# A change to a kernel

A Trainium2 kernel in Tile. Each change is traced through the code before it is run; then its result is given, and at the end why.

## The inputs

The reference program's inputs, by name, type and shape:

~~~text
x: float32 [64, 32, 256]
itok_B_1_198: int32 [64]
itok_B_0_7: int32 [64]
itok_B_0_6: int32 [64]
itok_B_0_15: int32 [64]
L0_cond_weights: float32 [200, 32, 32]
L0_attn_Wq: float32 [2048, 256]
L0_attn_Wk: float32 [2048, 256]
L0_attn_Wv: float32 [2048, 256]
L0_attn_Wg: float32 [2048, 256]
L0_attn_Wo: float32 [256, 2048]
L0_attn_Ws1: float32 [16, 256]
L0_attn_Ws2: float32 [1024, 16]
L0_attn_bs2: float32 [1024]
L0_attn_g_norm_weight: float32 [128]
L0_cond2_Wg: float32 [256, 1024]
L0_cond2_Wu: float32 [256, 1024]
L0_cond2_Wd: float32 [1024, 256]
L0_cond2_Ag: float32 [8, 256, 16]
L0_cond2_Bg: float32 [8, 16, 1024]
L0_cond2_Au: float32 [8, 256, 16]
L0_cond2_Bu: float32 [8, 16, 1024]
L0_cond2_Ad: float32 [8, 1024, 16]
L0_cond2_Bd: float32 [8, 16, 256]
L0_ffn_w1: float32 [682, 256]
L0_ffn_w3: float32 [682, 256]
L0_ffn_w2: float32 [256, 682]
L1_cond_W: float32 [256, 256]
L1_cond_A: float32 [8, 16, 256]
L1_cond_Bm: float32 [8, 256, 16]
L1_cond_scalings: float32 [8]
L1_attn_W_qkv: float32 [256, 768]
L1_attn_b_qkv: float32 [768]
L1_attn_W_dense: float32 [256, 256]
L1_attn_b_dense: float32 [256]
L1_cond2_W: float32 [16, 256, 256]
L1_cond2_b: float32 [16, 256]
L1_ffn_w_gate_up: float32 [1408, 256]
L1_ffn_w_down: float32 [256, 704]
~~~

## The kernel

This version passes the check below. Parts that the changes do not touch are left out, as marked.

~~~python
from contextlib import ExitStack
import numpy as np
import concourse.bass as bass
import concourse.tile as tile
from concourse import mybir
from concourse._compat import with_exitstack
F32 = mybir.dt.float32
I32 = mybir.dt.int32
AF = mybir.ActivationFunctionType
ALU = mybir.AluOpType
AX = mybir.AxisListType
P = 128
B = 64
T = 32
D = 256
NG = 16
ROUND = 12582912.0
_CONST = {}
_NCONST = 0
for _name, _n in (
    ("ident", 128), ("pair", 64), ("cos", 32), ("sin", 32), ("cos4", 4),
    ("sin4", 4), ("causal", 32), ("blk4", 4), ("blk8", 8), ("quad", 4), ("p_mod32", 1), ("p", 1), ("p_mod16", 1),
    ("row16", 1), ("head2", 2), ("out_row", 1),
):
    _CONST[_name] = (_NCONST, _NCONST + _n)
    _NCONST += _n
_IDX = {"cond_tok": (0, 16), "lora": (16, 80), "lora2": (80, 144), "expert": (144, 208), "expert_tok": (208, 224)}
_NIDX = 224
def _constants():
# ... lines 30 to 32 left out
    def put(name, a):
        lo, hi = _CONST[name]
        c[:, lo:hi] = np.asarray(a, f).reshape(P, hi - lo)
    same = p[:, None] // T == p[None, :] // T
    tri = (same & (p[:, None] <= p[None, :])).astype(f)
# ... lines 38 to 49 left out
    put("causal", np.where(np.arange(T)[None, :] > (p % T)[:, None], f(-1e30), f(0)))
    put("blk4", (p[:, None] // T == np.arange(4)[None, :]))
    put("blk8", (p[:, None] // 16 == np.arange(8)[None, :]))
    put("quad", (p[:, None] // 16 % 4 == np.arange(4)[None, :]))
# ... lines 54 to 56 left out
    put("out_row", p // 32 * 256 + p // 16 % 2 * 128 + p % 16)
    put("row16", p % 32 == 16)
    put("head2", (p[:, None] // 16 % 2 == np.arange(2)[None, :]))
    return c
@with_exitstack
def mk_kernel(
    ctx: ExitStack,
    tc: tile.TileContext,
    x_in, consts, idxs, condw, wqT, wkT, wvT, wgT, woT, ws1T, ws2T, gnw,
    cg, cu, cd, ag, bg, au, bu, ad, bd,
    f1T, f3T, f2T,
# ... lines 68 to 71 left out
):
    nc = tc.nc
    MULT, ADD, SUB, MAX, MIN = ALU.mult, ALU.add, ALU.subtract, ALU.max, ALU.min
    ctx.enter_context(tc.manual_schedule())
    keep = ctx.enter_context(tc.tile_pool(name="keep", bufs=1))
    psum = ctx.enter_context(tc.tile_pool(name="psum", bufs=8, space=bass.MemoryType.PSUM))
    def bank():
        return psum.tile([P, 512], F32, tag="ps", name="ps")
    ct = keep.tile([P, _NCONST], F32, tag="ct", name="ct")
    it = keep.tile([P, _NIDX], I32, tag="it", name="it")
    nc.sync.dma_start(out=it, in_=idxs)
    nc.sync.dma_start(out=ct, in_=consts)
    def const(name):
        lo, hi = _CONST[name]
        return ct[:, lo:hi]
    ident = const("ident")
    xq = [keep.tile([P, 2, D], F32, tag=f"x{q}", name=f"x{q}") for q in range(8)]
    def load_x(first, last):
        for q in range(first, last):
            nc.sync.dma_start(
                out=xq[q], in_=x_in[q * 256 : (q + 1) * 256, :].rearrange("(g p) f -> p g f", p=P)
            )
    load_x(0, 2)
    xg = [xq[g // 2][:, g % 2, :] for g in range(NG)]
    itf = keep.tile([P, _NIDX], F32, tag="itf", name="itf")
    def idx(name, of=itf):
        lo, hi = _IDX[name]
        return of[:, lo:hi]
    cidx = keep.tile([P, NG], I32, tag="cidx", name="cidx")
    nc.vector.tensor_copy(idx("cond_tok"), idx("cond_tok", it))
    nc.vector.tensor_scalar(cidx, idx("cond_tok"), 32.0, const("p_mod32"), MULT, ADD)
    scal = keep.tile([P, 1], F32, tag="scal", name="scal")
    gnwt = keep.tile([P, 1], F32, tag="gnwt", name="gnwt")
    ones = keep.tile([P, P], F32, tag="ones", name="ones")
    mhalf = keep.tile([P, 8], F32, tag="mhalf", name="mhalf")
    eidx = keep.tile([P, B], I32, tag="eidx", name="eidx")
    aidx = keep.tile([P, B], I32, tag="aidx", name="aidx")
    bidx = keep.tile([P, B], I32, tag="bidx", name="bidx")
    didx = keep.tile([P, NG], I32, tag="didx", name="didx")
    didf = keep.tile([P, NG], F32, tag="didf", name="didf")
    lidx = keep.tile([P, 8], I32, tag="lidx", name="lidx")
    lidf = keep.tile([P, 8], F32, tag="lidf", name="lidf")
    fold = keep.tile([P, P], F32, tag="fold", name="fold")
    def small_tables():
        rest = slice(_IDX["lora"][0], _NIDX)
        nc.vector.tensor_copy(itf[:, rest], it[:, rest])
        nc.vector.tensor_scalar(eidx, idx("expert"), 128.0, const("p"), MULT, ADD)
        nc.vector.tensor_scalar(aidx, idx("lora"), 128.0, const("p"), MULT, ADD)
        nc.vector.tensor_scalar(bidx, idx("lora"), 16.0, const("out_row"), MULT, ADD)
        folded = idx("expert")[:, :32]
        nc.vector.tensor_reduce(folded, ident.rearrange("p (r c) -> p c r", r=4), AX.X, ADD)
        nc.vector.tensor_copy(
            fold.rearrange("p (r c) -> p r c", r=4), folded.unsqueeze(1).to_broadcast([P, 4, 32])
        )
        own = idx("lora").rearrange("p (g b) -> p g b", b=4)
        of_group = keep.tile([P, NG, 4], F32, tag="m6", name="of_group")
        nc.vector.tensor_tensor(of_group, own, const("blk4").unsqueeze(1).to_broadcast([P, NG, 4]), MULT)
        nc.vector.tensor_reduce(didf, of_group, AX.X, ADD)
        nc.vector.tensor_scalar(didx, didf, 16.0, const("p_mod16"), MULT, ADD)
        nc.vector.tensor_scalar(idx("lora2", it), idx("lora2"), 128.0, const("p"), MULT, ADD)
        of_chunk = keep.tile([P, 8, 8], F32, tag="m6", name="of_chunk")
        nc.vector.tensor_tensor(
            of_chunk, idx("lora2").rearrange("p (c b) -> p c b", b=8),
            const("blk8").unsqueeze(1).to_broadcast([P, 8, 8]), MULT,
        )
        nc.vector.tensor_reduce(lidf, of_chunk, AX.X, ADD)
        nc.vector.tensor_scalar(lidx, lidf, 16.0, const("p_mod16"), MULT, ADD)
    slots = ctx.enter_context(tc.tile_pool(name="slots", bufs=10))
    def slot(name, shape):
        return slots.tile(shape, F32, tag="slot", name=name)
    kept = ctx.enter_context(tc.tile_pool(name="kept", bufs=1))
    f1 = kept.tile([P, 2, 768], F32, tag="f1", name="f1")
    f3 = kept.tile([P, 2, 768], F32, tag="f3", name="f3")
    f2w = kept.tile([P, 6, D], F32, tag="f2w", name="f2w")
    f13 = kept.tile([P, 2, P], F32, tag="f13", name="f13")
    guT = kept.tile([P, 2, 1408], F32, tag="guT", name="guT")
    dnT = kept.tile([P, 6, D], F32, tag="dnT", name="dnT")
    def largest(s, r, v):
        nc.vector.tensor_reduce(s, v, AX.X, MAX, apply_absolute_value=True)
        nc.vector.tensor_scalar(s, s, 1.0 / 127.0, 1e-8, MULT, MAX)
        nc.vector.reciprocal(r, s)
    def rounded(v, s, r):
        nc.vector.tensor_scalar(v, v, r, ROUND, MULT, ADD)
        nc.vector.tensor_scalar(v, v, ROUND, 127.0, SUB, MIN)
        nc.vector.tensor_scalar(v, v, -127.0, s, MAX, MULT)
    def prepare(pool):
        for t, src in ((f1, f1T), (f3, f3T), (f2w, f2T)):
            nc.scalar.dma_start(out=t, in_=src.rearrange("(c p) f -> p c f", p=P))
        nc.gpsimd.memset(dnT[:64, 5, :], 0.0)
        rows = [(wgu[k * P : (k + 1) * P, :], D) for k in range(11)]
        rows += [(wdown[k * P : (k + 1) * P, :], 704) for k in range(2)]
        tiles = {}
        def load_row(k):
            if k < len(rows):
                src, n = rows[k]
                t = pool.tile([P, n], F32, tag=f"row{n}", name=f"row{n}", bufs=2 if n == D else 1)
                nc.scalar.dma_start(out=t, in_=src)
                tiles[k] = t
        for t in (f1, f3, f2w):
            flat = t.rearrange("p c f -> p (c f)")
            part = pool.tile([P, 1], F32, tag="part", name="part")
# ... lines 173 to 177 left out
            s = pool.tile([P, 1], F32, tag="tsc", name="tsc")
            nc.vector.tensor_scalar(s, ps[:, :1], 1.0 / (682 * 256), None, MULT)
            r = pool.tile([P, 1], F32, tag="trc", name="trc")
# ... lines 181 to 192 left out
        for k, (_, n) in enumerate(rows):
            t = tiles.pop(k)
            s = pool.tile([P, 1], F32, tag="qs", name="qs")
            r = pool.tile([P, 1], F32, tag="qr", name="qr")
# ... lines 197 to 217 left out
            if k != 10:
                load_row(k + 2 if k < 10 else k + 1)
    def load(to, src):
        nc.sync.dma_start(out=to, in_=src)
        return to
# ... lines 223 to 245 left out
    dram = ctx.enter_context(tc.tile_pool(name="dram", bufs=1, space=bass.MemoryType.DRAM))
    alora = dram.tile([8 * P, 192], F32, tag="alora", name="alora")
    blora = dram.tile([8 * P, 2 * P], F32, tag="blora", name="blora")
    alin = dram.tile([8 * P, 32], F32, tag="alin", name="alin")
    blin = dram.tile([P, D], F32, tag="blin", name="blin")
    own_in = dram.tile([8 * P, D], F32, tag="own_in", name="own_in")
    own_out = dram.tile([8 * P, D], F32, tag="own_out", name="own_out")
    def tabulate():
        def ways_in(table, src, lo, rows):
            to = table.rearrange("(a p) v -> p a v", p=P)
            with nc.allow_non_contiguous_dma(reason="ranks of an adapter"):
                nc.sync.dma_start(
                    out=to[:, :, lo : lo + 16], in_=src[rows, :].rearrange("p (a i) -> p a i", i=16)
                )
        def every_other(k):
            return slice(k, D, 2)
# ... lines 262 to 264 left out
        def staged():
            return first.tile([P, D], F32, tag="sg", name="staged", bufs=2)
# ... lines 267 to 286 left out
        for i, src in enumerate((ag, au)):
# ... lines 288 to 302 left out
    first = ctx.enter_context(tc.tile_pool(name="first", bufs=1))
    chunks = [{} for _ in range(8)]
    def two(ap):
        return ap.rearrange("p (g f) -> p g f", g=2)
    def turned(of, name, pool, bufs=None, groups=(0, 1), to=None):
        ps = bank()
        for gi in groups:
            for c in range(2):
                nc.tensor.transpose(
                    ps[:, c * 256 + gi * P : c * 256 + (gi + 1) * P], of(gi, c), ident
                )
        t = pool.tile([P, 2, 256], F32, tag=name, name=name, bufs=bufs) if to is None else to
        cols = slice(groups[0] * P, (groups[-1] + 1) * P)
        nc.scalar.copy(t[:, :, cols], ps.rearrange("p (c t) -> p c t", c=2)[:, :, cols])
        return t
    def of_batch(m, ch):
        return m[:, ch * 8 : ch * 8 + 8].unsqueeze(2).to_broadcast([P, 8, T])
    def by_batch(ap):
        return ap.rearrange("p (b t) -> p b t", t=T)
    def tokens_in(ch):
        c = chunks[ch]
        third = ch % 3 == 2
        c["xT"] = turned(
            lambda gi, k: xq[ch][:, gi, :].rearrange("p (i two) -> p two i", two=2)[:, k, :],
            "xT3" if third else "xT", w if third else first, 1 if third else 2,
        )
    def tokens_back(ch):
        ps = bank()
        for gi in range(2):
            for k in range(2):
                nc.tensor.transpose(
                    ps[:, gi * 256 + k * P : gi * 256 + (k + 1) * P],
                    chunks[ch]["xT"][:, k, gi * P : (gi + 1) * P], ident,
                )
        nc.scalar.copy(
            xq[ch].rearrange("p g (i two) -> p g two i", two=2), ps.rearrange("p (g two i) -> p g two i", g=2, two=2)
        )
    def gather(to, table, at, held):
        if held:
            row = first.tile([P, 1], I32, tag="at", name="at", bufs=16)
            nc.vector.tensor_copy(row, at)
            at = row
        nc.gpsimd.indirect_dma_start(
            out=to, out_offset=None, in_=table, in_offset=bass.IndirectOffsetOnAxis(ap=at, axis=0)
        )
    def way_in(b):
        return mlp["ag", b // 4][:, b % 4 * 192 : (b % 4 + 1) * 192]
    def fetch_in(ch, b, held=True):
        gather(way_in(b), alora, aidx[:, ch * 8 + b : ch * 8 + b + 1], held)
    def way_out(b):
        return mlp["bx", b // 4][:, b % 4 * 256 : (b % 4 + 1) * 256]
    def fetch_out(ch, b, held=True):
        gather(way_out(b), blora, bidx[:, ch * 8 + b : ch * 8 + b + 1], held)
    def fetch_down(ch, gi, held=True):
        g = ch * 2 + gi
        gather(bdt[:, gi, :], bd, didx[:, g : g + 1], held)
    def fetch_linear(ch):
        rows = slice(ch * P, (ch + 1) * P)
        load(mlp["la"].rearrange("p j c i -> p (j c i)"), own_in[rows, :])
        load(mlp["lbt"], own_out[rows, :])
    def adapters_in(ch):
        c = chunks[ch]
        ps = bank()
        for gi in range(2):
# ... lines 367 to 374 left out
        c["u1"] = u1 = first.tile([P, 2, 4, T], F32, tag="sg", name="u1", bufs=2)
# ... lines 376 to 379 left out
    def adapters_spread(ch):
        c = chunks[ch]
        ps = bank()
# ... lines 383 to 385 left out
        u = first.tile([P, 2, 256], F32, tag="u", name="u")
# ... lines 387 to 391 left out
        c["hT"] = first.tile([P, 8, 256], F32, tag="hT", name="hT")
    def gate_up(ch, k):
        c = chunks[ch]
        part = slice(k % 4 * P, (k % 4 + 1) * P)
        ps = bank()
        c["gu", k] = ps
        for i, name in enumerate(("cgt", "cut")):
            for j in range(2):
                nc.tensor.matmul(
                    ps[:, i * 256 : (i + 1) * 256], lhsT=mlp[name, k // 4][:, j, part],
                    rhs=c["xT"][:, j, :], start=(i == 0 and j == 0), stop=False,
                )
    def gate_up_adapters(ch, g):
        c = chunks[ch]
        banks = [c.pop(("gu", 4 * g + r)) for r in range(4)]
# ... lines 407 to 415 left out
        for b, ps in enumerate(banks):
            sg = first.tile([P, 256], F32, tag="sg", name="sg", bufs=2)
            nc.scalar.activation(sg, ps[:, :256], AF.Silu)
            nc.vector.tensor_tensor(c["hT"][:, 4 * g + b, :], ps[:, 256:], sg, MULT)
    def down_adapters(ch):
        c = chunks[ch]
        ps = bank()
        for gi in range(2):
# ... lines 424 to 434 left out
    def down(ch):
        c = chunks[ch]
        ps = bank()
# ... lines 438 to 449 left out
        yT = big.tile([P, 2, 256], F32, tag="yT", name="yT")
        nc.scalar.copy(yT.rearrange("p c t -> p (c t)"), ps)
        c["yT"] = yT
        c["gT"] = first.tile([P, 8, 256], F32, tag="hT", name="gT")
        nc.gpsimd.memset(c["gT"][64:, 5, :], 0.0)
    def ffn_up(ch, k):
        c = chunks[ch]
        yT, gT = c["yT"], c["gT"]
        ps = bank()
        sg = first.tile([P, 256], F32, tag="sg", name="sg", bufs=2)
# ... lines 460 to 475 left out
    def ffn_down(ch):
        c = chunks[ch]
        ps = bank()
        for k in range(6):
            for i in range(2):
                nc.tensor.matmul(
                    ps[:, i * 256 : (i + 1) * 256], lhsT=f2w[:, k, i::2], rhs=c["gT"][:, k, :],
                    start=(k == 0 and i == 0), stop=(k == 5 and i == 1),
                )
        x = c["xT"].rearrange("p c t -> p (c t)")
        nc.vector.tensor_tensor(x, ps, x, ADD)
    def linear_adapters(ch):
        c = chunks[ch]
        ps = bank()
# ... lines 490 to 495 left out
        xa = big.tile([P, 2, 2, T], F32, tag="xa", name="xa")
        nc.vector.tensor_tensor(
            xa, ps[:, :64].rearrange("p (b t) -> p b t", b=2).unsqueeze(1).to_broadcast([P, 2, 2, T]),
            const("quad").rearrange("p (a b) -> p a b", a=2).unsqueeze(3).to_broadcast([P, 2, 2, T]), MULT,
        )
        c["xa"] = xa
    def linear(ch):
        c = chunks[ch]
        banks = [bank(), bank()]
        for gi in range(2):
# ... lines 506 to 511 left out
        for i in range(2):
            for gi in range(2):
                rows = slice(64 * gi, 64 * gi + 64)
                nc.tensor.matmul(
                    banks[gi][:, i * P : (i + 1) * P], lhsT=mlp["lbt"][rows, i * P : (i + 1) * P],
                    rhs=c["xa"][rows, :, :, :].rearrange("p a b t -> p (a b t)"), start=False, stop=(i == 1),
                )
        eT = big.tile([P, 2, 256], F32, tag="eT", name="eT", bufs=2)
        for gi in range(2):
            nc.scalar.copy(
                eT[:, :, gi * P : (gi + 1) * P], banks[gi][:, :256].rearrange("p (c t) -> p c t", c=2)
            )
        c["eT"] = eT
    with ExitStack() as s1:
        p1 = s1.enter_context(tc.tile_pool(name="p1", bufs=1))
        work = s1.enter_context(tc.tile_pool(name="work", bufs=2))
        preparing = prepare(s1.enter_context(tc.tile_pool(name="rows", bufs=2)))
        weights = {}
        def load_weights(hq, names=("wq", "wk", "wv", "wg", "wo")):
            got = weights.setdefault(hq, [])
            for name, src in (("wq", wqT), ("wk", wkT), ("wv", wvT), ("wg", wgT)):
                if name not in names:
                    continue
                t = slot(name, [P, 2, 512])
                cols = slice(hq * 512, (hq + 1) * 512)
                if name in ("wv", "wg"):
                    nc.sync.dma_start(out=t, in_=src[:, cols].rearrange("(c p) f -> p c f", p=P))
                else:
                    for c in range(2):
                        halves = src[c * P : (c + 1) * P, cols].rearrange(
                            "p (h half r) -> p half h r", h=4, half=2
                        )
                        for half in range(2):
                            nc.sync.dma_start(
                                out=t[:, c, half * 256 : (half + 1) * 256].rearrange(
                                    "p (h r) -> p h r", h=4
                                ),
                                in_=halves[:, half, :, :],
                            )
                got.append(t)
            if "wo" in names:
                t = slot("wo", [P, 4, D])
                nc.sync.dma_start(
                    out=t, in_=woT[hq * 512 : (hq + 1) * 512, :].rearrange("(h p) m -> p h m", p=P)
                )
                got.append(t)
        def scale_wo(hq):
            t = weights[hq][4]
            nc.vector.tensor_scalar(t, t, gnwt, None, MULT)
        ws1c = p1.tile([P, 2, 16], F32, tag="ws1c", name="ws1c")
        nc.sync.dma_start(out=ws1c, in_=ws1T.rearrange("(c p) r -> p c r", p=P))
        load_weights(0, ("wq", "wk"))
        ws2 = p1.tile([P, 1024], F32, tag="ws2", name="ws2")
        for i in range(4):
            nc.sync.dma_start(out=ws2[32 * i : 32 * i + 17, :], in_=ws2T)
        load_x(2, 4)
        load_weights(0, ("wv", "wg"))
        load_x(4, 8)
        nc.sync.dma_start(out=gnwt, in_=gnw)
        load_weights(0, ("wo",))
        nc.sync.dma_start(out=scal, in_=lscal)
        load_weights(1)
        ws1 = p1.tile([P, 2, 4, 32], F32, tag="ws1", name="ws1")
        nc.vector.memset(ws1, 0.0)
        cwt = p1.tile([P, NG, T], F32, tag="cwt", name="cwt")
        def gather_cond(q):
            for g in range(q * 4, q * 4 + 4):
                nc.gpsimd.indirect_dma_start(
                    out=cwt[:, g, :], out_offset=None, in_=condw,
                    in_offset=bass.IndirectOffsetOnAxis(ap=cidx[:, g : g + 1], axis=0),
                )
        hsT = [p1.tile([P, 2, 512], F32, tag=f"hsT{q}", name=f"hsT{q}") for q in range(4)]
        def condition(q):
            banks = [bank(), bank()]
            for gi in range(4):
                g = q * 4 + gi
                w4 = work.tile([P, 4, T], F32, tag="w4", name="w4")
                nc.vector.tensor_tensor(
                    w4,
                    cwt[:, g, :].unsqueeze(1).to_broadcast([P, 4, T]),
                    const("blk4").unsqueeze(2).to_broadcast([P, 4, T]),
                    MULT,
                )
                for c in range(2):
                    nc.tensor.matmul(
                        banks[c][:, gi * P : (gi + 1) * P],
                        lhsT=xg[g][:, c * P : (c + 1) * P],
                        rhs=w4.rearrange("p a b -> p (a b)"),
                        start=True, stop=True,
                    )
            for c in range(2):
                nc.scalar.copy(hsT[q][:, c, :], banks[c])
        rT = [p1.tile([P, 512], F32, tag=f"rT{q}", name=f"rT{q}") for q in range(4)]
        def low_rank(q):
            ps = bank()
            for c in range(2):
                nc.tensor.matmul(
                    ps, lhsT=ws1[:, c, :, :].rearrange("p i r -> p (i r)"), rhs=hsT[q][:, c, :],
                    start=(c == 0), stop=(c == 1),
                )
            nc.scalar.activation(rT[q], ps, AF.Identity, bias=const("row16"))
        gather_cond(0)
        gather_cond(1)
        nc.gpsimd.memset(mhalf, -0.5)
        nc.gpsimd.memset(ones, 1.0)
        condition(0)
        for i in range(4):
            nc.vector.tensor_copy(ws1[:, :, i, :16], ws1c)
        low_rank(0)
        cosb = const("cos").unsqueeze(1).to_broadcast([P, 16, T])
        sinb = const("sin").unsqueeze(1).to_broadcast([P, 16, T])
        steps = [(hq, q) for hq in range(4) for q in range(8)]
        state = [{} for _ in steps]
        def at(i):
            hq, q = steps[i]
            return hq, q, weights[hq], hsT[q // 2], (q % 2) * 256, state[i]
        def project_qk(i, which, pr):
            hq, q, w, hs, lo, s = at(i)
            wt = w[0 if which == "q" else 1]
            ps = bank()
            for half in range(2):
                for c in range(2):
                    nc.tensor.matmul(
                        ps[:, half * 256 : (half + 1) * 256],
                        lhsT=wt[:, c, half * 256 + pr * P : half * 256 + (pr + 1) * P],
                        rhs=hs[:, c, lo : lo + 256], start=(c == 0), stop=(c == 1),
                    )
            a = work.tile([P, 2, 256], F32, tag="ra", name="ra")
            b = work.tile([P, 2, 256], F32, tag="rb", name="rb")
            def by_t(ap):
                return ap.rearrange("p (b t) -> p b t", t=T)
            nc.vector.tensor_tensor(by_t(a.rearrange("p h t -> p (h t)")), by_t(ps), cosb, MULT)
            nc.vector.tensor_tensor(by_t(b.rearrange("p h t -> p (h t)")), by_t(ps), sinb, MULT)
            t = work.tile([P, 2, 256], F32, tag=f"{which}T", name=f"{which}T", bufs=2)
            nc.gpsimd.tensor_tensor(t[:, 0, :], a[:, 0, :], b[:, 1, :], SUB)
            nc.gpsimd.tensor_tensor(t[:, 1, :], a[:, 1, :], b[:, 0, :], ADD)
            s[which, pr] = t
        def by_parity(ap):
            return ap.rearrange("p (r e d) -> p r e d", r=2, e=2)
        def project_vg(i, which):
            hq, q, w, hs, lo, s = at(i)
            wt = w[2 if which == "v" else 3]
            for gi in range(2):
                ps = bank()
                for c in range(2):
                    nc.tensor.matmul(
                        ps, lhsT=hs[:, c, lo + gi * P : lo + (gi + 1) * P], rhs=wt[:, c, :],
                        start=(c == 0), stop=(c == 1),
                    )
                t = work.tile([P, 512], F32, tag=which, name=which, bufs=2)
                if which == "v":
                    nc.scalar.copy(t, ps)
                else:
                    to, of = by_parity(t), by_parity(ps)
                    nc.scalar.activation(to[:, :, 0, :], of[:, :, 0, :], AF.Silu)
                    for half in range(2):
                        here, there = slice(half * 64, half * 64 + 64), slice(64 - half * 64, P - half * 64)
                        nc.scalar.activation(to[here, :, 1, :], of[there, :, 1, :], AF.Silu)
                s[which, gi] = t
        E32 = float(np.exp(np.float32(32.0)))
        def slots_exp(i):
            hq, q, w, hs, lo, s = at(i)
            r = rT[q // 2]
            es = work.tile([P, 4, 256], F32, tag="es", name="es")
            banks = [bank() for _ in range(4)]
            for j in range(4):
                rows = slice(32 * j, 32 * j + 17)
                if j < 2:
                    l, m = r[rows, lo + j * P : lo + (j + 1) * P], ws2[rows, hq * 256 : (hq + 1) * 256]
                else:
                    c0 = hq * 256 + (j - 2) * P
                    l, m = ws2[rows, c0 : c0 + P], r[rows, lo : lo + 256]
                nc.tensor.matmul(banks[j][:, :256], lhsT=l, rhs=m, start=True, stop=True)
            for j in range(4):
                nc.scalar.activation(es[:, j, :], banks[j][:, :256], AF.Exp)
            s["es"] = es
        def slots_clip(i):
            flat = state[i]["es"].rearrange("p k m -> p (k m)")
            nc.vector.tensor_scalar(flat, flat, E32, 1.0 / E32, MIN, MAX)
        def quarters(product):
            for e in range(2):
                for at in range(2):
                    out = at ^ e
                    product(e, slice(64 * at, 64 * at + 64), slice(64 * out, 64 * out + 64))
        def cumsum(i):
            s = state[i]
            banks = [bank(), bank()]
            for gi in range(2):
                def product(e, rows, out):
                    nc.tensor.matmul(
                        banks[e][out, gi * P : (gi + 1) * P].rearrange("p (r m) -> p r m", r=2),
                        lhsT=const("pair")[rows, :],
                        rhs=by_parity(s["es"][:, gi, :])[rows, :, e, :], start=True, stop=True,
                    )
                quarters(product)
            t = work.tile([P, 2, 256], F32, tag="enz", name="enz")
# ... lines 708 to 710 left out
        def scores(i):
# ... lines 712 to 726 left out
            aT = work.tile([P, 2, 4, 64], F32, tag="aT", name="aT", bufs=1)
# ... lines 728 to 733 left out
        def attend(i):
# ... lines 735 to 738 left out
                def product(e, rows, out):
                    h = pr * 2 + e
                    nc.tensor.matmul(
                        banks[e][out, k * 64 : (k + 1) * 64], lhsT=s["aT"][rows, e, k, :],
                        rhs=s["es"][rows, gi, h * 64 : (h + 1) * 64], start=True, stop=True,
                    )
                quarters(product)
            ok = work.tile([P, 8, 64], F32, tag="ok", name="ok", bufs=1)
# ... lines 747 to 751 left out
            nmx = work.tile([P, 8], F32, tag="nmx", name="nmx")
            nc.vector.tensor_reduce(nmx, ok, AX.X, MAX, negate=True)
            qv = work.tile([P, 8, 64], F32, tag="qv", name="qv", bufs=1)
            rs = work.tile([P, 8], F32, tag="rs", name="rs")
# ... lines 756 to 761 left out
        def weigh(i):
            s = state[i]
            qe = work.tile([P, 512], F32, tag="qe", name="qe", bufs=1)
            nc.gpsimd.tensor_tensor(
                qe.rearrange("p (k e m) -> p e k m", k=4, e=2),
                s["qv"].rearrange("p (e k) m -> p e k m", e=2),
                s["enz"].rearrange("p e (k m) -> p e k m", k=4), MULT,
            )
            e2 = work.tile([P, 8], F32, tag="e2", name="e2")
            nc.vector.scalar_tensor_tensor(e2, s["rs"], 1e-5, s["rs"], MULT, MULT)
            s["qe"], s["e2"] = qe, e2
        def turn_qe(i):
            s = state[i]
            ps = bank()
            for k in range(4):
                nc.tensor.transpose(
                    ps[:, k * P : (k + 1) * P], s["qe"][:, k * P : (k + 1) * P], ident
                )
            t = work.tile([P, 4, P], F32, tag="qeT", name="qeT", bufs=1)
            nc.scalar.copy(t.rearrange("p k t -> p (k t)"), ps)
            s["qeT"] = t
        def mix(i):
# ... lines 784 to 797 left out
            w2T = work.tile([P, 2, 4, 64], F32, tag="w2T", name="w2T", bufs=1)
            for odd in range(2):
                nc.vector.tensor_tensor(
                    w2T[:, odd, :, :], banks[odd][:, :256].rearrange("p (k t) -> p k t", k=4),
                    const("pair").unsqueeze(1).to_broadcast([P, 4, 64]), MULT,
                )
            s["w2T"] = w2T
        def values(i):
            s = state[i]
            f = work.tile([P, 8], F32, tag="f", name="f")
# ... lines 808 to 812 left out
                def product(e, rows, out):
                    h = pr * 2 + e
                    nc.tensor.matmul(
                        po[e][out, k * P : (k + 1) * P], lhsT=s["w2T"][rows, e, k, :],
                        rhs=s["v", gi][rows, h * P : (h + 1) * P], start=True, stop=True,
                    )
                quarters(product)
            for e in range(2):
                for k in range(4):
                    sq = work.tile([P, P], F32, tag="sq", name="sq", bufs=1)
# ... lines 823 to 826 left out
        def norm(i):
            s = state[i]
            nc.vector.scalar_tensor_tensor(s["f"], s["f"], 1.0 / P, s["e2"], MULT, ADD)
            f2 = work.tile([P, 8], F32, tag="f2", name="f2")
            nc.gpsimd.tensor_tensor(f2, s["f"], mhalf, ALU.pow)
            s["f2"] = f2
        def gate(i):
            s = state[i]
            f2 = s["f2"]
            for gi in range(2):
                s["og", gi] = work.tile([P, 4, P], F32, tag="og", name="og")
            for k in range(4):
                for e in range(2):
                    gi, h = k // 2, k % 2 * 2 + e
                    nc.vector.scalar_tensor_tensor(
                        s["og", gi][:, h, :], s["po"][e][:, k * P : (k + 1) * P],
                        f2[:, e * 4 + k : e * 4 + k + 1], s["g", gi][:, h * P : (h + 1) * P], MULT, MULT,
                    )
        def turn_og(i):
            s = state[i]
            for gi in range(2):
# ... lines 848 to 850 left out
                t = work.tile([P, 4, P], F32, tag="ogT", name="ogT")
                to = t.rearrange("p (r e) t -> p r e t", e=2)
                of = ps.rearrange("p (r e t) -> p r e t", r=2, e=2)
                nc.scalar.copy(to[:, :, 0, :], of[:, :, 0, :])
                for half in range(2):
                    here, there = slice(half * 64, half * 64 + 64), slice(64 - half * 64, P - half * 64)
                    nc.scalar.copy(to[:, :, 1, here], of[:, :, 1, there])
                s["ogT", gi] = t
        def leave(i):
            hq, q, w, hs, lo, s = at(i)
            ps = bank()
            for gi in range(2):
                for h in range(4):
                    nc.tensor.matmul(
                        ps[:, gi * D : (gi + 1) * D], lhsT=s["ogT", gi][:, h, :], rhs=w[4][:, h, :],
                        start=(h == 0), stop=(h == 3),
                    )
            xf = xq[q].rearrange("p g f -> p (g f)")
            nc.vector.tensor_tensor(xf, ps, xf, ADD)
            s.clear()
        def turn(n):
            def on(i, f, *a):
                if 0 <= i < len(steps):
                    f(i, *a)
            def more(*at):
                if n in at:
                    next(beyond)
            def ahead():
                if 2 <= n < len(steps):
                    next(preparing, None)
            N = len(steps)
            on(n + 1, slots_exp)
# ... lines 883 to 888 left out
            more(N - 1)
            on(n + 1, project_qk, "q", 0)
            on(n + 1, project_qk, "k", 0)
            if n < 2:
                condition(n + 2)
            on(n - 1, values)
            on(n, attend)
# ... lines 896 to 901 left out
            on(n, weigh)
            on(n, project_vg, "v")
            on(n, project_vg, "g")
            if n < 2:
                low_rank(n + 2)
            if n < 1:
                gather_cond(n + 3)
            if n == 1:
                small_tables()
            ahead()
            more(N - 1)
            on(n, turn_qe)
            on(n - 1, turn_og)
# ... lines 915 to 934 left out
        for n in range(-1, len(steps) + 2):
# ... lines 936 to 947 left out
            if n >= 3:
                next(tabulating, None)
            if n in (8, 16):
                load_weights(n // 8 + 1)
            if n % 8 == 0 and n < 32:
                scale_wo(n // 8)
        for _ in preparing:
            pass
    w = ctx.enter_context(tc.tile_pool(name="w", bufs=1))
    big = ctx.enter_context(tc.tile_pool(name="big", bufs=1))
    work = ctx.enter_context(tc.tile_pool(name="work2", bufs=2))
    def load_w(name, shape, src):
        return load(w.tile(shape, F32, tag=name, name=name), src)
    bdt = w.tile([P, 2, D], F32, tag="bdt", name="bdt")
    for gi in range(2):
        fetch_down(0, gi, False)
    fetch_linear(0)
    ud = w.tile([P, 2, 4, T], F32, tag="ud", name="ud")
    nc.gpsimd.memset(ud.rearrange("p g b t -> p (g b t)"), 0.0)
    lw = load_w("lw", [P, 2, D], lwT.rearrange("(p c) f -> p c f", c=2))
    wqk = w.tile([P, 2, 4, 2, 2, 32], F32, tag="wqk", name="wqk")
    bqk = w.tile([P, 2, 2, 32], F32, tag="bqk", name="bqk")
    with nc.allow_non_contiguous_dma(reason="sixteen columns of a head"):
        for o in range(2):
            for which in range(2):
                for c in range(2):
                    for i in range(4):
                        load(
                            wqk[:, c, i, o, which, :].rearrange("p (h d) -> p h d", h=2),
                            wqkv[c * P : (c + 1) * P, :].rearrange(
                                "p (o i h s d) -> p o i s h d", o=2, i=4, h=2, s=3
                            )[:, o, i, which, :, :],
                        )
                for i in range(4):
                    load(
                        bqk[32 * i : 32 * i + 32, o, which, :].rearrange("p (h d) -> p h d", h=2),
                        bqkv.rearrange("(o i h s d) -> o i s h d", o=2, i=4, h=2, s=3)[
                            o, i, which, :, :
                        ].partition_broadcast(32),
                    )
        wv = w.tile([P, 2, 16, 16], F32, tag="wv2", name="wv2")
# ... lines 989 to 993 left out
    vt = w.tile([P, 2, 16, 16], F32, tag="vt", name="vt")
    def queries_keys(ch):
        c = chunks[ch]
        qk = work.tile([P, 2, 4, 128], F32, tag="qk", name="qk", bufs=1)
        for gi in range(2):
# ... lines 999 to 1012 left out
        ra = work.tile([P, 64, 4], F32, tag="ra4", name="ra4", bufs=1)
        rb = work.tile([P, 64, 4], F32, tag="rb4", name="rb4", bufs=1)
        flat = qk.rearrange("p g b f -> p (g b f)")
        v = flat.rearrange("p (x d) -> p x d", d=16)
        def freq(name, lo, n):
            return const(name)[:, lo : lo + n].unsqueeze(1).to_broadcast([P, 64, n])
        nc.vector.tensor_tensor(ra, v[:, :, 0:4], freq("cos4", 0, 4), MULT)
# ... lines 1020 to 1022 left out
        qkT = work.tile([P, 16, 2, T], F32, tag="qkT", name="qkT", bufs=1)
        nc.vector.transpose(qkT.rearrange("p k s t -> p (k s t)"), flat)
        kb = work.tile([P, 16, 2, T], F32, tag="kb", name="kb", bufs=1)
# ... lines 1026 to 1030 left out
        ps = bank()
        for gi in range(2):
# ... lines 1033 to 1041 left out
    def attn_scores(ch, k):
# ... lines 1043 to 1045 left out
        banks = c["banks"]
# ... lines 1047 to 1057 left out
        s = work.tile([P, 2, 16, T], F32, tag="sc", name="sc", bufs=1)
# ... lines 1059 to 1065 left out
        mx = work.tile([P, 32], F32, tag="mx2", name="mx2")
# ... lines 1067 to 1069 left out
    def attn_exp(ch):
        c = chunks[ch]
        flat = c["s"].rearrange("p h j -> p (h j)")
        nc.scalar.activation(flat, flat, AF.Exp, scale=0.25)
    def attn_weights(ch):
        c = chunks[ch]
        rs = work.tile([P, 32], F32, tag="rs2", name="rs2")
        nc.vector.tensor_reduce(rs, c["s"], AX.X, ADD)
        nc.vector.reciprocal(rs, rs)
        nc.vector.tensor_tensor(c["s"], c["s"], rs.unsqueeze(2).to_broadcast([P, 32, T]), MULT)
        pT = work.tile([P, 32, T], F32, tag="pT", name="pT", bufs=1)
        nc.vector.transpose(pT.rearrange("p h t -> p (h t)"), c["s"].rearrange("p h j -> p (h j)"))
        c["pT"] = pT
    def attn_values(ch, heads=4):
        c = chunks[ch]
        banks = [bank() for _ in range(4)]
        tiles = 8 // heads
        for gi in range(2):
# ... lines 1088 to 1100 left out
        aoT = work.tile([P, 4, 4, T], F32, tag="aoT", name="aoT", bufs=1)
        own = const("quad") if heads == 4 else const("head2")
# ... lines 1103 to 1112 left out
        ps = bank()
# ... lines 1114 to 1124 left out
    def fetch(ch, b):
        got = experts.setdefault(ch, {})
        if b < 8:
            at, table = eidx[:, ch * 8 + b : ch * 8 + b + 1], ew
            t = work.tile([P, 2, D], F32, tag="we", name="we", bufs=8)
            to = t.rearrange("p c f -> p (c f)")
            got[b] = t
        else:
            at, table = idx("expert_tok", it)[:, ch * 2 + b - 8 : ch * 2 + b - 7], eb
            if b == 8:
                got[8] = work.tile([P, 2, D], F32, tag="eb", name="eb", bufs=1)
            to = got[8][:, b - 8, :]
        gather(to, table, at, True)
    def run_experts(ch, groups=(0, 1)):
        c = chunks[ch]
        got = experts[ch]
        bias = got[8]
        ps = bank()
        for gi in groups:
# ... lines 1144 to 1150 left out
        if groups[0] == 0:
            c["y"] = work.tile([P, 2, D], F32, tag="y", name="y", bufs=1)
            c["y3T"] = work.tile([P, 2, 256], F32, tag="y3T", name="y3T", bufs=1)
# ... lines 1154 to 1157 left out
        s = work.tile([P, 2], F32, tag="ys", name="ys")
        r = work.tile([P, 2], F32, tag="yr", name="yr")
        largest(s[:, :n], r[:, :n], y[:, g, :] if n > 1 else y[:, groups[0], :])
        for i, gi in enumerate(groups):
            rounded(y[:, gi, :], s[:, i : i + 1], r[:, i : i + 1])
    def turn_y(ch, groups=(0, 1)):
        c = chunks[ch]
        turned(lambda gi, k: c["y"][:, gi, k * P : (k + 1) * P], "", None, None, groups, c["y3T"])
    def quant_up(ch, gi):
        c = chunks[ch]
        h = work.tile([P, 704], F32, tag="h", name="h")
        for n in range(2):
# ... lines 1170 to 1178 left out
            sg = work.tile([P, 352], F32, tag="sg2", name="sg2")
# ... lines 1180 to 1182 left out
    def quant_h(ch, gi):
        h = chunks[ch]["h", gi]
        s = work.tile([P, 1], F32, tag="hs", name="hs")
        r = work.tile([P, 1], F32, tag="hr", name="hr")
        largest(s, r, h)
        rounded(h, s, r)
    def turn_h(ch, gi):
        c = chunks[ch]
        if gi == 0:
            c["h3T"] = work.tile([P, 2, 6, P], F32, tag="h3T", name="h3T", bufs=1)
        h, h3T = c["h", gi], c["h3T"]
        ps, last = bank(), bank()
        for k in range(4):
            nc.tensor.transpose(ps[:, k * P : (k + 1) * P], h[:, k * P : (k + 1) * P], ident)
        for k, lo in ((0, 512), (1, 576)):
            nc.tensor.transpose(last[:, k * P : (k + 1) * P], h[:, lo : lo + P], ident)
        nc.scalar.copy(h3T[:, gi, 0:4, :], ps.rearrange("p (k t) -> p k t", k=4))
        nc.scalar.copy(h3T[:, gi, 4:6, :], last[:, :256].rearrange("p (k t) -> p k t", k=2))
    def quant_down(ch, gi):
        c = chunks[ch]
        apart = ch >= 5
        if gi == 0:
            c["res"] = work.tile([P, 2, D], F32, tag="res", name="res", bufs=1)
        if gi == 0 or apart:
            c["last"] = bank()
        ps, res = c["last"], c["res"]
# ... lines 1209 to 1222 left out
        def on(i, f, *a):
            if 0 <= i < 8:
                f(i, *a)
        last = n == 7
        begun = n == 0
        def gu(*ks):
            for k in ks:
                if not begun:
                    on(n, gate_up, k)
# ... lines 1232 to 1352 left out
        for gi in range(2):
# ... lines 1354 to 1357 left out
def kernel(**inputs):
# ... lines 1359 to 1361 left out
    def per_token(i):
        return np.repeat(i.reshape(NG, 4).T, T, axis=0)
    def to_all(i):
        return np.broadcast_to(i[None, :], (P, i.shape[0]))
    idxs = np.concatenate(
        [
            per_token(a["itok_B_1_198"]), to_all(a["itok_B_0_7"]), to_all(a["itok_B_0_6"]),
            to_all(a["itok_B_0_15"]), per_token(a["itok_B_0_15"]),
        ],
        axis=1,
    )
    def ranks(m):
        return m.transpose(1, 0, 2).reshape(m.shape[1], -1)
    def padded(m, axis):
        pad = [(0, 0), (0, 0)]
        pad[axis] = (0, 768 - m.shape[axis])
        return np.pad(m, pad)
# ... lines 1379 to 1418 left out
    for name, v in arrays.items():
        v = np.ascontiguousarray(v)
        sent[f"in_{name}"] = v
        args.append(
            nc.dram_tensor(f"in_{name}", v.shape, mybir.dt.from_np(v.dtype), kind="ExternalInput").ap()
        )
    args.append(nc.dram_tensor("out_0", (B * T, D), F32, kind="ExternalOutput").ap())
# ... lines 1426 to 1430 left out
~~~

## The check

Each version is built for the chip and then run in the instruction-level simulator with its race detector on. The run must end, and the outputs must be finite and agree with the reference within bounds. A version can fail by a data race, a semaphore race, a deadlock, NaN or inf, wrong values, a read of memory that it has not written, or a refusal by the build. The simulator fills memory that was never written with NaN and refuses most reads of bytes that still belong to an earlier tile. Tile gives a tile its slot at its first write; tiles of one tag take their slots in the order in which the code first writes them, while other ready work may be reordered; a deadlock over slots is found when the kernel is built.

## Change 1, to the kernel above

~~~diff
--- before.py
+++ after.py
@@ -79,8 +79,8 @@
         return psum.tile([P, 512], F32, tag="ps", name="ps")
     ct = keep.tile([P, _NCONST], F32, tag="ct", name="ct")
     it = keep.tile([P, _NIDX], I32, tag="it", name="it")
-    nc.sync.dma_start(out=it, in_=idxs)
-    nc.sync.dma_start(out=ct, in_=consts)
+    nc.sync.dma_start(out=it[:, :16], in_=idxs[:, :16])
+    nc.scalar.dma_start(out=ct, in_=consts)
     def const(name):
         lo, hi = _CONST[name]
         return ct[:, lo:hi]
@@ -559,14 +559,23 @@
             t = weights[hq][4]
             nc.vector.tensor_scalar(t, t, gnwt, None, MULT)
         ws1c = p1.tile([P, 2, 16], F32, tag="ws1c", name="ws1c")
-        nc.sync.dma_start(out=ws1c, in_=ws1T.rearrange("(c p) r -> p c r", p=P))
-        load_weights(0, ("wq", "wk"))
+        nc.scalar.dma_start(out=ws1c, in_=ws1T.rearrange("(c p) r -> p c r", p=P))
+        for name, src, queue in (("wq", wqT, nc.sync), ("wk", wkT, nc.scalar)):
+            t, to = slot(f"{name}p", [P, 2, 512]), slot(name, [P, 2, 512])
+            queue.dma_start(out=t, in_=src[:, :512].rearrange("(c p) f -> p c f", p=P))
+            weights.setdefault(0, []).append(to)
+            for c in range(2):
+                nc.scalar.copy(
+                    to[:, c, :].rearrange("p (half h r) -> p half h r", half=2, h=4),
+                    t[:, c, :].rearrange("p (h half r) -> p half h r", h=4, half=2),
+                )
         ws2 = p1.tile([P, 1024], F32, tag="ws2", name="ws2")
         for i in range(4):
             nc.sync.dma_start(out=ws2[32 * i : 32 * i + 17, :], in_=ws2T)
-        load_x(2, 4)
+        load_x(2, 6)
         load_weights(0, ("wv", "wg"))
-        load_x(4, 8)
+        load_x(6, 8)
+        nc.sync.dma_start(out=it[:, 16:], in_=idxs[:, 16:])
         nc.sync.dma_start(out=gnwt, in_=gnw)
         load_weights(0, ("wo",))
         nc.sync.dma_start(out=scal, in_=lscal)
@@ -581,43 +590,48 @@
                     in_offset=bass.IndirectOffsetOnAxis(ap=cidx[:, g : g + 1], axis=0),
                 )
         hsT = [p1.tile([P, 2, 512], F32, tag=f"hsT{q}", name=f"hsT{q}") for q in range(4)]
-        def condition(q):
+        own = first.tile([P, NG, 4, T], F32, tag="hT", name="own")
+        def own_weights(lo, hi):
+            shape = [P, hi - lo, 4, T]
+            nc.vector.tensor_tensor(
+                own[:, lo:hi, :, :], cwt[:, lo:hi, :].unsqueeze(2).to_broadcast(shape),
+                const("blk4").unsqueeze(1).unsqueeze(3).to_broadcast(shape), MULT,
+            )
+        def condition(q, halves=(0, 1)):
             banks = [bank(), bank()]
-            for gi in range(4):
+            for gi in range(halves[0] * 2, halves[-1] * 2 + 2):
                 g = q * 4 + gi
-                w4 = work.tile([P, 4, T], F32, tag="w4", name="w4")
-                nc.vector.tensor_tensor(
-                    w4,
-                    cwt[:, g, :].unsqueeze(1).to_broadcast([P, 4, T]),
-                    const("blk4").unsqueeze(2).to_broadcast([P, 4, T]),
-                    MULT,
-                )
                 for c in range(2):
                     nc.tensor.matmul(
                         banks[c][:, gi * P : (gi + 1) * P],
                         lhsT=xg[g][:, c * P : (c + 1) * P],
-                        rhs=w4.rearrange("p a b -> p (a b)"),
+                        rhs=own[:, g, :, :].rearrange("p a b -> p (a b)"),
                         start=True, stop=True,
                     )
+            cols = slice(halves[0] * 256, halves[-1] * 256 + 256)
             for c in range(2):
-                nc.scalar.copy(hsT[q][:, c, :], banks[c])
+                nc.scalar.copy(hsT[q][:, c, cols], banks[c][:, cols])
         rT = [p1.tile([P, 512], F32, tag=f"rT{q}", name=f"rT{q}") for q in range(4)]
-        def low_rank(q):
+        def low_rank(q, halves=(0, 1)):
+            cols = slice(halves[0] * 256, halves[-1] * 256 + 256)
             ps = bank()
             for c in range(2):
                 nc.tensor.matmul(
-                    ps, lhsT=ws1[:, c, :, :].rearrange("p i r -> p (i r)"), rhs=hsT[q][:, c, :],
+                    ps[:, cols], lhsT=ws1[:, c, :, :].rearrange("p i r -> p (i r)"), rhs=hsT[q][:, c, cols],
                     start=(c == 0), stop=(c == 1),
                 )
-            nc.scalar.activation(rT[q], ps, AF.Identity, bias=const("row16"))
-        gather_cond(0)
-        gather_cond(1)
+            nc.scalar.activation(rT[q][:, cols], ps[:, cols], AF.Identity, bias=const("row16"))
+        for q in range(4):
+            gather_cond(q)
         nc.gpsimd.memset(mhalf, -0.5)
         nc.gpsimd.memset(ones, 1.0)
-        condition(0)
         for i in range(4):
             nc.vector.tensor_copy(ws1[:, :, i, :16], ws1c)
-        low_rank(0)
+        own_weights(0, 1)
+        own_weights(1, 2)
+        condition(0, (0,))
+        low_rank(0, (0,))
+        own_weights(2, 4)
         cosb = const("cos").unsqueeze(1).to_broadcast([P, 16, T])
         sinb = const("sin").unsqueeze(1).to_broadcast([P, 16, T])
         steps = [(hq, q) for hq in range(4) for q in range(8)]
@@ -889,6 +903,9 @@
             more(N - 1)
             on(n + 1, project_qk, "q", 0)
             on(n + 1, project_qk, "k", 0)
+            if n == -1:
+                condition(0, (1,))
+                own_weights(4, 8)
             if n < 2:
                 condition(n + 2)
             on(n - 1, values)
@@ -902,12 +919,14 @@
             on(n, weigh)
             on(n, project_vg, "v")
             on(n, project_vg, "g")
+            if n == -1:
+                low_rank(0, (1,))
+                own_weights(8, 16)
             if n < 2:
                 low_rank(n + 2)
-            if n < 1:
-                gather_cond(n + 3)
             if n == 1:
                 small_tables()
+                next(preparing)
             ahead()
             more(N - 1)
             on(n, turn_qe)
~~~

### Trace

1. The hunks, in order.
   - (a) `it` is split: columns 0:16 load first. `ct` moves to the scalar queue.
   - (b) `ws1c` moves to the scalar queue. wq and wk of hq 0 load into staging tiles `wqp`, `wkp` (tag "slot", bufs=10) and are permuted by `nc.scalar.copy`.
   - (c) x loads become `load_x(2, 6)` and `load_x(6, 8)`; `it[:, 16:]` loads after them.
   - (d) `own` [P,16,4,32] in pool `first`, tag "hT", replaces `w4`. `condition` and `low_rank` take `halves`. All gathers move to the front.
   - (e) Turn -1 gains `condition(0, (1,))` and `own_weights(4, 8)`.
   - (f) Turn -1 gains `low_rank(0, (1,))` and `own_weights(8, 16)`. `gather_cond(n + 3)` goes, and turn 1 gains `next(preparing)`.

2. Split of `it`. Does a reader touch columns 16:224 before they are loaded? The early reader is `idx("cond_tok", it)`, columns 0:16. Columns 16 up are first read among the printed lines in `small_tables`, `itf[:, rest]` with rest = 16:224, at n=1. The DMA `it[:, 16:]` is emitted in the preamble, so Tile puts a semaphore between them. The write of `idx("lora2", it)` comes after that copy. `ct` crosses to another queue, and its readers wait on its DMA whichever queue issues it.

3. Layout of wq and wk. The old load put source column h*128 + half*64 + r at half*256 + h*64 + r. Now `t[:, c, :]` is viewed as (h half r), read as half h r, and written to `to[:, c, :]` as (half h r) with half=2, h=4, r=64. For h=1, half=1, r=0: source 192, destination 320; the old code gives 256+64 = 320. The copies use three free dims, SBUF to SBUF on ScalarE, which may read and write SBUF. `weights[0]` becomes [wq, wk], then wv, wg, then wo, so `w[0]`..`w[3]` and `weights[hq][4]` are unchanged.

4. Slots. First writes in order: wqp, wq, wkp, wk, wv0, wg0, wo0, wq1, wk1, wv1 make 10; wg1 is the 11th and wo1 the 12th. Can this deadlock? wqp's last readers are two scalar copies that need only the wqp DMA, issued earlier on sync. wkp's DMA is on the scalar queue, after wq's copies and before its own copies. Both staging tiles end before `load_weights(1)` is reached, and neither end depends on a later sync DMA. Slots come from a free pool, so wg1 and wo1 take the two staging slots.

5. Would strict rotation differ? Then wo1 would take wq0's slot, freed only by `project_qk(7)` in turn 6, and sync DMAs of `tabulate` from n=3 would queue behind it. The allocator hands out free slots, so that order does not apply; it remains the residual risk. After staging, live tiles are at most 5 + 5 = 10, as before, when `load_weights(2)` runs at n=8.

6. `own`: 16*4*32*4 = 8192 bytes, equal to hT's 8*256*4 = 8192, so the tag does not grow; `w4` frees space. `first` is opened before `s1`, so the name exists. Its last reader is `condition(3)` at n=1. The printed later tiles of tag "hT" belong to chunk work; `tabulate` starts only at n=3. The next tile waits for the release, and nothing in `condition(3)` depends on that tile. The local `own` in `small_tables` is a separate name.

7. `own_weights` operands. cwt is [P,n,1,T] broadcast over 4, blk4 is [P,1,4,1] broadcast over n and T, the output is [P,n,4,T]: three free dims, as the passing `xa` product uses. Values: own[g,a,t] = cwt[g,t]*blk4[a], the old w4.

8. Is every `own[:, g]` written before it is read? Preamble: groups 0 and 1, then `condition(0, (0,))` runs gi 0, 1. `own_weights(2, 4)` precedes turn -1, where `condition(0, (1,))` uses g 2, 3. `own_weights(4, 8)` precedes `condition(1)`, g 4..7. `own_weights(8, 16)` in turn -1 precedes `condition(2)` at n=0 (g 8..11) and `condition(3)` at n=1 (g 12..15). All 16 gathers are emitted before the first of these, and `cidx` is computed for all 16 columns early, so removing `gather_cond(n + 3)` loses nothing.

9. Half banks. `condition(0, (0,))` writes columns 0:256 and copies exactly those; the second half uses a fresh pair, 256:512. Does a `start=True` in the same bank spoil its neighbour? The Trainium skill's PSUM page says it clears bits over the bank, not data, and each of these matmuls is a complete group, so nothing is lost. `low_rank` writes and reads `ps[:, cols]` only, its two c matmuls being one group.

10. Readers of hsT[0] and rT[0]. At n=-1, `slots_exp(0)` and `project_qk(0)` have lo=0 and read 0:256, written in the preamble. At n=0, step 1 has lo=256; hsT's second half and rT's second half were written in turn -1. `project_vg(0)` reads 0:256. Step 2, at n=1, uses hsT[1] and rT[1], produced by `condition(1)` and `low_rank(1)` at n=-1. A middle trip, step 6, uses index 3, written at n=1. No early read.

11. ws1 is zeroed whole and then filled by four VectorE copies before `low_rank(0, (0,))`; Tile orders the pair and ws1c's DMA.

12. Bank pressure at turn -1: `slots_exp` takes 4, `project_qk` one each, `condition` 2 + 2, each evacuated by an op emitted in the same helper. None is kept over the added calls, so eight banks rotate without a cycle.

13. `next(preparing)` at n=1 follows `small_tables`, so `fold` and itf are written; `ones` was set in the preamble. It moves the first part one turn earlier. The generator has 13 rows, so its first `next` cannot be exhausted. Parts of `prepare` are left out; the printed parts name no tile that would be unwritten then.

14. x order: `load_x(2, 6)` then `load_x(6, 8)` still covers q = 2..7 once each, before `condition(1)` reads xq[2] and xq[3].

15. Weighing. No certain fault appears. The riskiest new access is the twelve-tile sequence through ten slots; it closes because both staging tiles are dead after the scalar copies, which precede `load_weights(1)`. Next is the half-written hsT[0], closed by lo=0 for step 0 and by `condition(0, (1,))` and `low_rank(0, (1,))` inside turn -1. The forecast is a pass, with a small remainder for slot deadlock.

Verdict before the run: it passes the check (chance of passing: 86 in 100).

### Result

The version passed the check. It also gave the right result on a Trainium2 chip.

## Why change 1 passed

A near version deadlocked:

~~~text
DeadlockException: Deadlock detected!
Tile wq_128 (needed by I-237, InstTensorCopy from kernel.py::572) is waiting for a slot of tag 'slot' of pool 'slots' (bufs=10); all of that tag's slots are held by wg_144, wg_165, wk_158, wkp_130, wo_150, wo_167, wq_153, wqp_127, wv_142, wv_163.
If the tiles on a line above must be live at the same time, raise bufs= for their tag or give some of them another tag.
  line 1451, in kernel: with tile.TileContext(nc) as tc:
~~~

From that version to this one:

~~~diff
--- before.py
+++ after.py
@@ -561,14 +561,10 @@
         ws1c = p1.tile([P, 2, 16], F32, tag="ws1c", name="ws1c")
         nc.scalar.dma_start(out=ws1c, in_=ws1T.rearrange("(c p) r -> p c r", p=P))
-        plain = []
         for name, src, queue in (("wq", wqT, nc.sync), ("wk", wkT, nc.scalar)):
             t, to = slot(f"{name}p", [P, 2, 512]), slot(name, [P, 2, 512])
             queue.dma_start(out=t, in_=src[:, :512].rearrange("(c p) f -> p c f", p=P))
-            plain.append((t, to))
             weights.setdefault(0, []).append(to)
-        def halves_first(which, copy):
-            t, to = plain[which]
             for c in range(2):
-                copy(
+                nc.scalar.copy(
                     to[:, c, :].rearrange("p (half h r) -> p half h r", half=2, h=4),
                     t[:, c, :].rearrange("p (h half r) -> p half h r", h=4, half=2),
@@ -634,8 +630,6 @@
         own_weights(0, 1)
         own_weights(1, 2)
-        halves_first(0, nc.scalar.copy)
         condition(0, (0,))
         low_rank(0, (0,))
-        halves_first(1, nc.vector.tensor_copy)
         own_weights(2, 4)
         cosb = const("cos").unsqueeze(1).to_broadcast([P, 16, T])
~~~

The place that could most easily have broken is tag "slot": twelve tiles (two staging, five of hq 0, five of hq 1) share `bufs=10`. The permuting `nc.scalar.copy` stands directly after each staging `queue.dma_start`, so `wq` and `wk` of hq 0 are the second and fourth first writes. Both staging tiles have had their last read in code order before `load_weights(1)`, and the eleventh and twelfth tiles, `wg` and `wo` of hq 1, can wait for the two staging slots.

In the near version the permuting copies, those of `wk` by `nc.vector.tensor_copy`, stood in `halves_first`, called after `own_weights(1, 2)` and after `low_rank(0, (0,))`, past `load_weights(1)`. By then ten DMA-written tiles held every slot: `wqp_127`, `wkp_130`, `wv_142`, `wg_144`, `wo_150`, `wq_153`, `wk_158`, `wv_163`, `wg_165`, `wo_167`. The message names `wq_128`, needed by I-237, waiting. `wqp_127` is released only after the copy that writes `wq_128`, which has no slot: a cycle.

The deciding rule, stated by the check's text and borne out by the message, is that a tile takes its slot at its first write, in code order, not at `slot(...)`, which both versions call at the same place. The near version's build gave no program.

The trace in hindsight. The forecast was right. Step 4 decided it: its order of first writes, ten then `wg` eleventh and `wo` twelfth, recounts correctly, and the near version's list of ten holders shows the same count from the other side. The result settles the doubt left in step 5 about a slot deadlock; strict rotation as such is not run. It also bears out the half-written `hsT[0]` and `rT[0]` in step 10 and the early `next(preparing)`. Step 13 rested on left-out lines of `prepare`; steps 6 and 12 rested partly on left-out users of tag "hT" and of the banks.

To carry over. When a change adds staging tiles to a shared tag, list the tiles by first write rather than by `tile()` call, and check that the copy which ends each staging tile has its destination's first write before later loads fill `bufs`.
